# A change to a kernel

A Trainium2 kernel in Tile for eight cores. Each change is traced through the code before it is run; then its result is given, and at the end why.

## The inputs

From the reference program:

~~~python
kernel_name = 'mk_adj_resnorm_d1_adj_r2_447996'
_drawn_inputs = setup_float32
def setup_float32(seed: int=0):
    np.random.seed(seed)
    _w = jnp.asarray
    def _rec_inputs():
        import jax
        import jax.numpy as jnp
        _gk = jax.random.key(0)
        x = -0.0001538 + 1 * jax.random.normal(jax.random.fold_in(_gk, 1), (32, 256, 384), jnp.float32)
        _a = jax.random.bernoulli(jax.random.fold_in(_gk, 2), 0.03125, (32, 256, 256))
        _a = jnp.logical_or(_a, jnp.swapaxes(_a, -1, -2))
        _a = jnp.logical_or(_a, jnp.eye(256, dtype=bool))
        _af = _a.astype(jnp.float32)
        _af = _af * jax.random.uniform(jax.random.fold_in(_gk, 3), (32, 256, 256), jnp.float32, 0.05, 4.42607)
        adj = _af
        return (x, adj)
    x, adj = _rec_inputs()
    def _L0_gnn_setup():
        import jax, jax.numpy as jnp
        import numpy as np
        NUM_HEADS = 12
        HIDDEN = 384
        HEAD = HIDDEN // NUM_HEADS
        SCALE = HIDDEN ** (-0.5)
        key = jax.random.key(0)
        ks = jax.random.split(key, 8)
        B, N = (16, 256)
        std = HIDDEN ** (-0.5)
        return {'x': jax.random.normal(ks[0], (B, N, HIDDEN), dtype=jnp.float32), 'encoding_bias': jax.random.normal(ks[1], (B, N, N), dtype=jnp.float32), 'Wq': jax.random.normal(ks[2], (HIDDEN, HIDDEN), dtype=jnp.float32) * std, 'Wk': jax.random.normal(ks[3], (HIDDEN, HIDDEN), dtype=jnp.float32) * std, 'Wv': jax.random.normal(ks[4], (HIDDEN, HIDDEN), dtype=jnp.float32) * std, 'bv': jax.random.normal(ks[5], (HIDDEN,), dtype=jnp.float32) * 0.01, 'Wo': jax.random.normal(ks[6], (HIDDEN, HIDDEN), dtype=jnp.float32) * std, 'bo': jax.random.normal(ks[7], (HIDDEN,), dtype=jnp.float32) * 0.01}
    _L0_gnn_all = _L0_gnn_setup()
    _L0_gnn_in = {k: v for k, v in _L0_gnn_all.items() if k in ('Wq', 'Wk', 'Wv', 'bv', 'Wo', 'bo')}
    del _L0_gnn_all
    return {'x': x, 'adj': adj, 'L0_gnn_Wq': _L0_gnn_in['Wq'], 'L0_gnn_Wk': _L0_gnn_in['Wk'], 'L0_gnn_Wv': _L0_gnn_in['Wv'], 'L0_gnn_bv': _L0_gnn_in['bv'], 'L0_gnn_Wo': _L0_gnn_in['Wo'], 'L0_gnn_bo': _L0_gnn_in['bo']}
def setup_float32(seed=0):
    import zlib
    import numpy as np
    out = dict(_drawn_inputs(seed))
    spreads = {}
    factors = {'L0_gnn_bv': 5.199, 'L0_gnn_bo': 5.737}
    for name, (base, spread) in spreads.items():
        noise = np.random.default_rng([zlib.crc32(name.encode()), seed]).standard_normal(out[name].shape)
        drawn = base * np.exp(spread * noise) if base else spread * noise
        out[name] = jnp.asarray(drawn.astype(out[name].dtype))
    for name, factor in factors.items():
        out[name] = (out[name] * factor).astype(out[name].dtype)
    return out
def setup_inputs():
    return {k: jnp.asarray(v).astype(jnp.bfloat16) for k, v in setup_float32(0).items()}
~~~

## The kernel

This version passes the check below.

~~~python
import concourse.bass as bass
from concourse import mybir
from concourse.libnrt import (
    PhysicalAddress,
    get_dma_mask_from_physical,
    logical_to_physical_core_id,
)
from concourse.masks import make_identity
BF16 = mybir.dt.bfloat16
F32 = mybir.dt.float32
ALU = mybir.AluOpType
AF = mybir.ActivationFunctionType
ENG = mybir.EngineType
N_CORES = 8
B, N, H = 32, 256, 384
HEADS, HD = 12, 32
BPC = B // N_CORES
SCALE = H ** -0.5
EPS = 1e-5
def input_shard_spec():
    return {
        "x": (("core_a", "core_b", "hbm"), None, None),
        "adj": (("core_a", "core_b", "hbm"), None, None),
    }
def bcast(ap, shape):
    return ap.broadcast_to(shape)
def kernel(tc, ins, outs):
    nc = tc.nc
    x, adj, out = ins["x"], ins["adj"], outs[0]
    w_in = {k: ins["L0_gnn_W" + k] for k in "qkvo"}
    with (
        tc.sbuf_pool(name="const", bufs=1) as const,
        tc.sbuf_pool(name="work", bufs=3) as work,
        tc.sbuf_pool(name="small", bufs=4) as small,
        tc.psum_pool(name="ps_s", bufs=2) as ps_s,
        tc.psum_pool(name="ps_o", bufs=1) as ps_o,
        tc.psum_pool(name="ps_m", bufs=2) as ps_m,
    ):
        ident = const.tile([128, 128], BF16, name="ident")
        make_identity(nc, ident[:])
        mhalf = const.tile([128, 2], F32, name="mhalf")
        nc.gpsimd.memset(mhalf[:], -0.5)
        xs = const.tile([128, BPC, 2, H], BF16, name="xs")
        xb = const.tile([128, BPC, 2, H], BF16, name="xb")
        adjs = const.tile([128, BPC, 2, N], BF16, name="adjs")
        ws = {k: const.tile([128, 3, H], BF16, name="w" + k) for k in "qkvo"}
        bvb = const.tile([128, H], BF16, name="bvb")
        bob = const.tile([128, H], BF16, name="bob")
        nc.sync.dma_start(out=xs[:, 0], in_=x[0].rearrange("(p t) h -> p t h", t=2))
        nc.scalar.dma_start(out=ws["q"][:], in_=w_in["q"][:, :].rearrange("(o p) i -> p o i", p=128))
        nc.sync.dma_start(out=ws["k"][:], in_=w_in["k"][:, :].rearrange("(o p) i -> p o i", p=128))
        nc.scalar.dma_start(out=adjs[:], in_=adj[:, :, :].rearrange("b (p t) m -> p b t m", t=2))
        nc.sync.dma_start(out=ws["v"][:], in_=w_in["v"][:, :].rearrange("(o p) i -> p o i", p=128))
        nc.scalar.dma_start(out=xs[:, 1:], in_=x[1:, :, :].rearrange("b (p t) h -> p b t h", t=2))
        nc.sync.dma_start(out=ws["o"][:], in_=w_in["o"][:, :].rearrange("(o p) i -> p o i", p=128))
        nc.gpsimd.dma_start(out=bvb[:], in_=ins["L0_gnn_bv"][:].unsqueeze(0).broadcast_to([128, H]))
        nc.gpsimd.dma_start(out=bob[:], in_=ins["L0_gnn_bo"][:].unsqueeze(0).broadcast_to([128, H]))
        v1 = const.tile([128, BPC, 2, HEADS, HD + 1], BF16, name="v1")
        nc.gpsimd.memset(v1[:, :, :, :, HD : HD + 1], 1.0)
        xT = const.tile([128, BPC, 3, N], BF16, name="xT")
        wT = {k: const.tile([128, 3, H], BF16, name="wT" + k) for k in "qkvo"}
        E = const.tile([128, BPC, 2 * N], BF16, name="E")
        qk = const.tile([128, BPC, 3, 2, N], BF16, name="qk")
        every = [const.tile([128, N_CORES, 2 * H], BF16, name=f"every{b}") for b in range(BPC)]
        def transpose_w(k):
            for ic in range(3):
                pt = ps_m.tile([128, H], BF16, name="pm")
                for oc in range(3):
                    nc.tensor.transpose(
                        pt[:, oc * 128 : (oc + 1) * 128],
                        ws[k][:, oc, ic * 128 : (ic + 1) * 128],
                        ident[:],
                    )
                nc.any.tensor_copy(out=wT[k][:, ic, :], in_=pt[:])
        def transpose_x(b):
            pt = ps_m.tile([128, 3, N], BF16, name="pm")
            for ic in range(3):
                for t in range(2):
                    nc.tensor.transpose(
                        pt[:, ic, t * 128 : (t + 1) * 128],
                        xs[:, b, t, ic * 128 : (ic + 1) * 128],
                        ident[:],
                    )
            nc.vector.tensor_copy(out=xT[:, b], in_=pt[:])
        def adj_exp(b):
            pt = ps_m.tile([128, 2, 2, 128], BF16, name="pm")
            for s in range(2):
                for t in range(2):
                    nc.tensor.transpose(
                        pt[:, s, t, :],
                        adjs[:, b, t, :].rearrange("p (m s) -> p s m", s=2)[:, s, :],
                        ident[:],
                    )
            nc.scalar.activation(out=E[:, b, :], in_=pt[:].rearrange("p a b c -> p (a b c)"), func=AF.Exp)
        def project_qk(b, g):
            pq = ps_m.tile([128, 2, N], F32, name="pm")
            for i, k in enumerate("qk"):
                for ic in range(3):
                    nc.tensor.matmul(
                        pq[:, i, :],
                        lhsT=wT[k][:, ic, g * 128 : (g + 1) * 128],
                        rhs=xT[:, b, ic, :],
                        start=ic == 0,
                        stop=ic == 2,
                    )
            nc.vector.tensor_copy(out=qk[:, b, g], in_=pq[:])
        def project_v(b):
            for s in range(2):
                pv = ps_m.tile([128, H], F32, name="pm")
                for ic in range(3):
                    nc.tensor.matmul(
                        pv[:],
                        lhsT=xT[:, b, ic, s * 128 : (s + 1) * 128],
                        rhs=wT["v"][:, ic, :],
                        start=ic == 0,
                        stop=ic == 2,
                    )
                nc.vector.tensor_tensor(
                    out=v1[:, b, s, :, 0:HD],
                    in0=pv[:].rearrange("p (h d) -> p h d", d=HD),
                    in1=bvb[:].rearrange("p (h d) -> p h d", d=HD),
                    op=ALU.add,
                )
        def attend(b, po):
            for g in range(3):
                for hp in range(2):
                    s_ps = ps_s.tile([128, 2, 2, N], F32, name="s_ps")
                    for s in range(2):
                        for j2 in range(2):
                            j = hp * 2 + j2
                            r = slice(32 * j, 32 * j + 32)
                            nc.tensor.matmul(
                                s_ps[:, j2, s, :],
                                lhsT=qk[r, b, g, 1, s * 128 : (s + 1) * 128],
                                rhs=qk[r, b, g, 0, :],
                                start=True,
                                stop=True,
                                tile_position=(32 * j, 0),
                            )
                    p_sb = work.tile([128, 2, 2 * N], BF16, name="p_sb")
                    nc.scalar.activation(
                        out=p_sb[:], in_=s_ps[:].rearrange("p a b c -> p a (b c)"), func=AF.Exp, scale=SCALE
                    )
                    p_w = work.tile([128, 2, 2, N], BF16, name="p_w")
                    nc.vector.tensor_tensor(
                        out=p_w[:].rearrange("p a b c -> p a (b c)"),
                        in0=p_sb[:],
                        in1=E[:, b, :].unsqueeze(1).broadcast_to([128, 2, 2 * N]),
                        op=ALU.mult,
                    )
                    for j2 in range(2):
                        h = g * 4 + hp * 2 + j2
                        for t in range(2):
                            for s in range(2):
                                nc.tensor.matmul(
                                    po[t][:, h, :],
                                    lhsT=p_w[:, j2, s, t * 128 : (t + 1) * 128],
                                    rhs=v1[:, b, s, h, :],
                                    start=s == 0,
                                    stop=s == 1,
                                )
        def finish(b, po):
            on = work.tile([128, 2, H], BF16, name="on")
            pt = ps_m.tile([128, 3, 2, 128], BF16, name="pm")
            oT = work.tile([128, 3, 2, 128], BF16, name="oT")
            for t in range(2):
                rec = small.tile([128, HEADS, 1], F32, name="rec")
                nc.vector.reciprocal(out=rec[:], in_=po[t][:, :, HD : HD + 1])
                nc.vector.tensor_tensor(
                    out=on[:, t].rearrange("p (h d) -> p h d", d=HD),
                    in0=po[t][:, :, 0:HD],
                    in1=rec[:].broadcast_to([128, HEADS, HD]),
                    op=ALU.mult,
                )
                for c in range(3):
                    nc.tensor.transpose(pt[:, c, t, :], on[:, t, c * 128 : (c + 1) * 128], ident[:])
            nc.vector.tensor_copy(out=oT[:], in_=pt[:])
            res = const.tile([128, 2, H], BF16, name=f"res{b}")
            mv = small.tile([128, 2, 2], F32, name="mv")
            pys = []
            for t in range(2):
                py = ps_m.tile([128, H], F32, name="pm")
                pys.append(py)
                nc.tensor.matmul(py[:], lhsT=ident[:], rhs=xb[:, b, t, :], start=True, stop=False)
                for c in range(3):
                    nc.tensor.matmul(py[:], lhsT=oT[:, c, t, :], rhs=wT["o"][:, c, :], start=False, stop=c == 2)
                st = small.tile([128, 6], F32, name="st")
                nc.vector.bn_stats(out=st[:], in_=py[:])
                nc.vector.bn_aggr(out=mv[:, t, :], in_=st[:])
            veps = small.tile([128, 2], F32, name="veps")
            rstd = small.tile([128, 2], F32, name="rstd")
            nc.gpsimd.tensor_scalar(veps[:], mv[:, :, 1], EPS, None, ALU.add)
            nc.gpsimd.tensor_tensor(out=rstd[:], in0=veps[:], in1=mhalf[:], op=ALU.pow)
            for t in range(2):
                nc.vector.tensor_scalar(
                    res[:, t, :], pys[t][:], mv[:, t, 0:1], rstd[:, t : t + 1], ALU.subtract, ALU.mult
                )
            return res
        for k in "qkvo":
            transpose_w(k)
        for b in range(BPC):
            nc.gpsimd.tensor_tensor(
                out=xb[:, b], in0=xs[:, b], in1=bob[:].unsqueeze(1).broadcast_to([128, 2, H]), op=ALU.add
            )
        ress = []
        for b in range(BPC):
            transpose_x(b)
            adj_exp(b)
            for g in range(3):
                project_qk(b, g)
            project_v(b)
            po = [ps_o.tile([128, HEADS, HD + 1], F32, name=f"po{t}") for t in range(2)]
            attend(b, po)
            ress.append(finish(b, po))
        with tc.collective(
            replica_groups=[list(range(8))], shared_outs=[e[:] for e in every], sems=BPC
        ) as cc:
            for arm in tc.SwitchCoreId([ENG.Pool, ENG.SP], n=128):
                rank = arm.logical % 8
                dst = logical_to_physical_core_id(arm.logical - rank, arm.node_id_4, trn_type="TRN2")
                src = arm.pa.phys
                if rank:
                    pa = PhysicalAddress.from_phys(dst)
                    for b in range(BPC):
                        cc.remote_dma(
                            every[b][:, rank, :],
                            ress[b][:].rearrange("p t h -> p (t h)"),
                            remote_sem=cc.sems[b],
                            pid=pa.pnc,
                            routing_id=pa.rid,
                            dma_engine_mask=get_dma_mask_from_physical(src, dst),
                        )
                else:
                    cc.wait_entry_barrier(synchronizes=[e[:] for e in every])
                    inc = 0
                    for r in range(1, 8):
                        peer = logical_to_physical_core_id(arm.logical + r, arm.node_id_4, trn_type="TRN2")
                        inc += bin(get_dma_mask_from_physical(peer, dst)).count("1")
                    for b in range(BPC):
                        nc.sync.dma_start(
                            out=out[b].rearrange("(p t) h -> p t h", t=2), in_=ress[b][:]
                        )
                        cc.wait_inc(cc.sems[b], inc, acquire=[every[b][:]])
                        nc.sync.dma_start(
                            out=out[:, :, :].rearrange("(r b) (p t) h -> p r b (t h)", b=BPC, t=2)[:, 1:, b, :],
                            in_=every[b][:, 1:, :],
                        )
~~~

## The check

Each version is built for the chip and then run in the instruction-level simulator with its race detector on. The run must end, and the outputs must be finite and agree with the reference within bounds. A version can fail by a data race, a semaphore race, a deadlock, NaN or inf, wrong values, a read of memory that it has not written, or a refusal by the build. The simulator fills memory that was never written with NaN and refuses most reads of bytes that still belong to an earlier tile. Tile gives a tile its slot at its first write; tiles of one tag take their slots in the order in which the code first writes them, while other ready work may be reordered; a deadlock over slots is found when the kernel is built. The race detector takes semaphore waits and drains, with what follows from them, as order. Queue order serves between TensorE's matmuls and transposes, except in the row-tile case below; on another engine it does not order a compute instruction's write after an earlier compute instruction's read, whatever the distance. It also counts as data races, when nothing orders them, two engines on one PSUM bank and 32-partition quadrant, reads included; two matmuls from different row tiles of one tiling mode into one bank and quadrant; and two Pool instructions in which different Q7 cores both read or both write the same 16 partitions, the cores being counted from each operand's start partition. A wait on an engine's compute instruction covers its earlier compute instructions. Most reads of SBUF or PSUM bytes last written under another tensor's name are refused, padding included.

## Change 1, to the kernel above

~~~diff
--- before.py
+++ after.py
@@ -32,7 +32,7 @@
         tc.sbuf_pool(name="const", bufs=1) as const,
         tc.sbuf_pool(name="work", bufs=3) as work,
         tc.sbuf_pool(name="small", bufs=4) as small,
-        tc.psum_pool(name="ps_s", bufs=2) as ps_s,
+        tc.psum_pool(name="ps_s", bufs=1) as ps_s,
         tc.psum_pool(name="ps_o", bufs=1) as ps_o,
         tc.psum_pool(name="ps_m", bufs=2) as ps_m,
     ):
@@ -40,129 +40,142 @@
         make_identity(nc, ident[:])
         mhalf = const.tile([128, 2], F32, name="mhalf")
         nc.gpsimd.memset(mhalf[:], -0.5)
-        xs = const.tile([128, BPC, 2, H], BF16, name="xs")
-        xb = const.tile([128, BPC, 2, H], BF16, name="xb")
-        adjs = const.tile([128, BPC, 2, N], BF16, name="adjs")
-        ws = {k: const.tile([128, 3, H], BF16, name="w" + k) for k in "qkvo"}
+        xs = [const.tile([128, 2, H], BF16, name=f"xs{b}") for b in range(BPC)]
+        xb = [const.tile([128, 2, H], BF16, name=f"xb{b}") for b in range(BPC)]
+        adjs = [const.tile([128, 2, N], BF16, name=f"adjs{b}") for b in range(BPC)]
+        wn = {(k, o): const.tile([128, H], BF16, name=f"w{k}{o}") for k in "qkvo" for o in range(3)}
         bvb = const.tile([128, H], BF16, name="bvb")
         bob = const.tile([128, H], BF16, name="bob")
-        nc.sync.dma_start(out=xs[:, 0], in_=x[0].rearrange("(p t) h -> p t h", t=2))
-        nc.scalar.dma_start(out=ws["q"][:], in_=w_in["q"][:, :].rearrange("(o p) i -> p o i", p=128))
-        nc.sync.dma_start(out=ws["k"][:], in_=w_in["k"][:, :].rearrange("(o p) i -> p o i", p=128))
-        nc.scalar.dma_start(out=adjs[:], in_=adj[:, :, :].rearrange("b (p t) m -> p b t m", t=2))
-        nc.sync.dma_start(out=ws["v"][:], in_=w_in["v"][:, :].rearrange("(o p) i -> p o i", p=128))
-        nc.scalar.dma_start(out=xs[:, 1:], in_=x[1:, :, :].rearrange("b (p t) h -> p b t h", t=2))
-        nc.sync.dma_start(out=ws["o"][:], in_=w_in["o"][:, :].rearrange("(o p) i -> p o i", p=128))
+        def load_w(eng, k, o):
+            eng.dma_start(out=wn[k, o][:], in_=w_in[k][o * 128 : (o + 1) * 128, :])
+        def load_x(eng, b):
+            eng.dma_start(out=xs[b][:], in_=x[b].rearrange("(p t) h -> p t h", t=2))
+        def load_adj(eng, b):
+            eng.dma_start(out=adjs[b][:], in_=adj[b].rearrange("(p t) m -> p t m", t=2))
+        load_w(nc.sync, "q", 0)
+        load_x(nc.scalar, 0)
+        load_w(nc.sync, "k", 0)
+        load_adj(nc.scalar, 0)
+        load_w(nc.sync, "v", 0)
+        load_w(nc.scalar, "v", 1)
+        load_w(nc.sync, "v", 2)
         nc.gpsimd.dma_start(out=bvb[:], in_=ins["L0_gnn_bv"][:].unsqueeze(0).broadcast_to([128, H]))
+        load_w(nc.sync, "q", 1)
+        load_w(nc.sync, "k", 1)
+        load_w(nc.sync, "q", 2)
+        load_w(nc.sync, "k", 2)
+        load_x(nc.sync, 1)
+        load_adj(nc.sync, 1)
         nc.gpsimd.dma_start(out=bob[:], in_=ins["L0_gnn_bo"][:].unsqueeze(0).broadcast_to([128, H]))
-        v1 = const.tile([128, BPC, 2, HEADS, HD + 1], BF16, name="v1")
-        nc.gpsimd.memset(v1[:, :, :, :, HD : HD + 1], 1.0)
-        xT = const.tile([128, BPC, 3, N], BF16, name="xT")
-        wT = {k: const.tile([128, 3, H], BF16, name="wT" + k) for k in "qkvo"}
-        E = const.tile([128, BPC, 2 * N], BF16, name="E")
-        qk = const.tile([128, BPC, 3, 2, N], BF16, name="qk")
+        for o in range(3):
+            load_w(nc.sync, "o", o)
+        for b in range(2, BPC):
+            load_x(nc.sync, b)
+            load_adj(nc.sync, b)
+        v1 = [const.tile([128, 2, HEADS, HD + 1], BF16, name=f"v1{b}") for b in range(BPC)]
+        for b in range(BPC):
+            nc.gpsimd.memset(v1[b][:, :, :, HD : HD + 1], 1.0)
+        xT = [const.tile([128, 3, N], BF16, name=f"xT{b}") for b in range(BPC)]
+        wT = const.tile([128, 4, 3, H], BF16, name="wT")
+        E = [const.tile([128, 2 * N], BF16, name=f"E{b}") for b in range(BPC)]
+        qk = {(b, g): const.tile([128, 2, N], BF16, name=f"qk{b}{g}") for b in range(BPC) for g in range(3)}
         every = [const.tile([128, N_CORES, 2 * H], BF16, name=f"every{b}") for b in range(BPC)]
-        def transpose_w(k):
-            for ic in range(3):
-                pt = ps_m.tile([128, H], BF16, name="pm")
-                for oc in range(3):
-                    nc.tensor.transpose(
-                        pt[:, oc * 128 : (oc + 1) * 128],
-                        ws[k][:, oc, ic * 128 : (ic + 1) * 128],
-                        ident[:],
-                    )
-                nc.any.tensor_copy(out=wT[k][:, ic, :], in_=pt[:])
+        wslot = {k: i for i, k in enumerate("qkvo")}
+        def transpose_w(parts, copy):
+            pt = ps_m.tile([128, len(parts), 3, 128], BF16, name="pm")
+            for i, (k, o) in enumerate(parts):
+                for ic in range(3):
+                    nc.tensor.transpose(pt[:, i, ic, :], wn[k, o][:, ic * 128 : (ic + 1) * 128], ident[:])
+            for i, (k, o) in enumerate(parts):
+                copy(out=wT[:, wslot[k], :, o * 128 : (o + 1) * 128], in_=pt[:, i])
         def transpose_x(b):
             pt = ps_m.tile([128, 3, N], BF16, name="pm")
             for ic in range(3):
                 for t in range(2):
                     nc.tensor.transpose(
-                        pt[:, ic, t * 128 : (t + 1) * 128],
-                        xs[:, b, t, ic * 128 : (ic + 1) * 128],
-                        ident[:],
-                    )
-            nc.vector.tensor_copy(out=xT[:, b], in_=pt[:])
+                        pt[:, ic, t * 128 : (t + 1) * 128], xs[b][:, t, ic * 128 : (ic + 1) * 128], ident[:]
+                    )
+            nc.vector.tensor_copy(out=xT[b][:], in_=pt[:])
         def adj_exp(b):
             pt = ps_m.tile([128, 2, 2, 128], BF16, name="pm")
             for s in range(2):
                 for t in range(2):
                     nc.tensor.transpose(
                         pt[:, s, t, :],
-                        adjs[:, b, t, :].rearrange("p (m s) -> p s m", s=2)[:, s, :],
+                        adjs[b][:, t, :].rearrange("p (m s) -> p s m", s=2)[:, s, :],
                         ident[:],
                     )
-            nc.scalar.activation(out=E[:, b, :], in_=pt[:].rearrange("p a b c -> p (a b c)"), func=AF.Exp)
+            nc.scalar.activation(out=E[b][:], in_=pt[:].rearrange("p a b c -> p (a b c)"), func=AF.Exp)
         def project_qk(b, g):
             pq = ps_m.tile([128, 2, N], F32, name="pm")
-            for i, k in enumerate("qk"):
+            for i in range(2):
                 for ic in range(3):
                     nc.tensor.matmul(
                         pq[:, i, :],
-                        lhsT=wT[k][:, ic, g * 128 : (g + 1) * 128],
-                        rhs=xT[:, b, ic, :],
+                        lhsT=wT[:, i, ic, g * 128 : (g + 1) * 128],
+                        rhs=xT[b][:, ic, :],
                         start=ic == 0,
                         stop=ic == 2,
                     )
-            nc.vector.tensor_copy(out=qk[:, b, g], in_=pq[:])
-        def project_v(b):
+            nc.scalar.copy(out=qk[b, g][:], in_=pq[:])
+        def project_v(b, s):
+            pv = ps_m.tile([128, H], F32, name="pm")
+            for ic in range(3):
+                nc.tensor.matmul(
+                    pv[:],
+                    lhsT=xT[b][:, ic, s * 128 : (s + 1) * 128],
+                    rhs=wT[:, 2, ic, :],
+                    start=ic == 0,
+                    stop=ic == 2,
+                )
+            nc.vector.tensor_tensor(
+                out=v1[b][:, s, :, 0:HD],
+                in0=pv[:].rearrange("p (h d) -> p h d", d=HD),
+                in1=bvb[:].rearrange("p (h d) -> p h d", d=HD),
+                op=ALU.add,
+            )
+        def scores(b, g):
+            ss = [ps_s.tile([128, 2, 2, N], F32, name=f"s_ps{hp}") for hp in range(2)]
             for s in range(2):
-                pv = ps_m.tile([128, H], F32, name="pm")
-                for ic in range(3):
+                for j in range(4):
+                    r = slice(32 * j, 32 * j + 32)
                     nc.tensor.matmul(
-                        pv[:],
-                        lhsT=xT[:, b, ic, s * 128 : (s + 1) * 128],
-                        rhs=wT["v"][:, ic, :],
-                        start=ic == 0,
-                        stop=ic == 2,
-                    )
+                        ss[j // 2][:, j % 2, s, :],
+                        lhsT=qk[b, g][r, 1, s * 128 : (s + 1) * 128],
+                        rhs=qk[b, g][r, 0, :],
+                        start=True,
+                        stop=True,
+                        tile_position=(32 * j, 0),
+                    )
+            pws = []
+            for hp in range(2):
+                p_sb = work.tile([128, 2, 2 * N], BF16, name="p_sb")
+                nc.scalar.activation(
+                    out=p_sb[:], in_=ss[hp][:].rearrange("p a b c -> p a (b c)"), func=AF.Exp, scale=SCALE
+                )
+                p_w = work.tile([128, 2, 2, N], BF16, name="p_w", bufs=4)
                 nc.vector.tensor_tensor(
-                    out=v1[:, b, s, :, 0:HD],
-                    in0=pv[:].rearrange("p (h d) -> p h d", d=HD),
-                    in1=bvb[:].rearrange("p (h d) -> p h d", d=HD),
-                    op=ALU.add,
-                )
-        def attend(b, po):
-            for g in range(3):
-                for hp in range(2):
-                    s_ps = ps_s.tile([128, 2, 2, N], F32, name="s_ps")
+                    out=p_w[:].rearrange("p a b c -> p a (b c)"),
+                    in0=p_sb[:],
+                    in1=E[b][:].unsqueeze(1).broadcast_to([128, 2, 2 * N]),
+                    op=ALU.mult,
+                )
+                pws.append(p_w)
+            return pws
+        def attend(b, g, pws, po):
+            for j in range(4):
+                h = g * 4 + j
+                for t in range(2):
                     for s in range(2):
-                        for j2 in range(2):
-                            j = hp * 2 + j2
-                            r = slice(32 * j, 32 * j + 32)
-                            nc.tensor.matmul(
-                                s_ps[:, j2, s, :],
-                                lhsT=qk[r, b, g, 1, s * 128 : (s + 1) * 128],
-                                rhs=qk[r, b, g, 0, :],
-                                start=True,
-                                stop=True,
-                                tile_position=(32 * j, 0),
-                            )
-                    p_sb = work.tile([128, 2, 2 * N], BF16, name="p_sb")
-                    nc.scalar.activation(
-                        out=p_sb[:], in_=s_ps[:].rearrange("p a b c -> p a (b c)"), func=AF.Exp, scale=SCALE
-                    )
-                    p_w = work.tile([128, 2, 2, N], BF16, name="p_w")
-                    nc.vector.tensor_tensor(
-                        out=p_w[:].rearrange("p a b c -> p a (b c)"),
-                        in0=p_sb[:],
-                        in1=E[:, b, :].unsqueeze(1).broadcast_to([128, 2, 2 * N]),
-                        op=ALU.mult,
-                    )
-                    for j2 in range(2):
-                        h = g * 4 + hp * 2 + j2
-                        for t in range(2):
-                            for s in range(2):
-                                nc.tensor.matmul(
-                                    po[t][:, h, :],
-                                    lhsT=p_w[:, j2, s, t * 128 : (t + 1) * 128],
-                                    rhs=v1[:, b, s, h, :],
-                                    start=s == 0,
-                                    stop=s == 1,
-                                )
-        def finish(b, po):
-            on = work.tile([128, 2, H], BF16, name="on")
-            pt = ps_m.tile([128, 3, 2, 128], BF16, name="pm")
-            oT = work.tile([128, 3, 2, 128], BF16, name="oT")
+                        nc.tensor.matmul(
+                            po[t][:, h, :],
+                            lhsT=pws[j // 2][:, j % 2, s, t * 128 : (t + 1) * 128],
+                            rhs=v1[b][:, s, h, :],
+                            start=s == 0,
+                            stop=s == 1,
+                        )
+        def normalize(b, po):
+            on = work.tile([128, 2, H], BF16, name="on", bufs=2)
             for t in range(2):
                 rec = small.tile([128, HEADS, 1], F32, name="rec")
                 nc.vector.reciprocal(out=rec[:], in_=po[t][:, :, HD : HD + 1])
@@ -172,46 +185,82 @@
                     in1=rec[:].broadcast_to([128, HEADS, HD]),
                     op=ALU.mult,
                 )
+            return on
+        def transpose_o(on):
+            pt = ps_m.tile([128, 2, 3, 128], BF16, name="pm")
+            oT = work.tile([128, 2, 3, 128], BF16, name="oT", bufs=2)
+            for t in range(2):
                 for c in range(3):
-                    nc.tensor.transpose(pt[:, c, t, :], on[:, t, c * 128 : (c + 1) * 128], ident[:])
+                    nc.tensor.transpose(pt[:, t, c, :], on[:, t, c * 128 : (c + 1) * 128], ident[:])
             nc.vector.tensor_copy(out=oT[:], in_=pt[:])
-            res = const.tile([128, 2, H], BF16, name=f"res{b}")
-            mv = small.tile([128, 2, 2], F32, name="mv")
-            pys = []
-            for t in range(2):
-                py = ps_m.tile([128, H], F32, name="pm")
-                pys.append(py)
-                nc.tensor.matmul(py[:], lhsT=ident[:], rhs=xb[:, b, t, :], start=True, stop=False)
-                for c in range(3):
-                    nc.tensor.matmul(py[:], lhsT=oT[:, c, t, :], rhs=wT["o"][:, c, :], start=False, stop=c == 2)
-                st = small.tile([128, 6], F32, name="st")
-                nc.vector.bn_stats(out=st[:], in_=py[:])
-                nc.vector.bn_aggr(out=mv[:, t, :], in_=st[:])
-            veps = small.tile([128, 2], F32, name="veps")
-            rstd = small.tile([128, 2], F32, name="rstd")
-            nc.gpsimd.tensor_scalar(veps[:], mv[:, :, 1], EPS, None, ALU.add)
-            nc.gpsimd.tensor_tensor(out=rstd[:], in0=veps[:], in1=mhalf[:], op=ALU.pow)
-            for t in range(2):
-                nc.vector.tensor_scalar(
-                    res[:, t, :], pys[t][:], mv[:, t, 0:1], rstd[:, t : t + 1], ALU.subtract, ALU.mult
-                )
-            return res
-        for k in "qkvo":
-            transpose_w(k)
+            return oT
+        def output(b, t, oT, res):
+            py = ps_m.tile([128, H], F32, name="pm")
+            nc.tensor.matmul(py[:], lhsT=ident[:], rhs=xb[b][:, t, :], start=True, stop=False)
+            for c in range(3):
+                nc.tensor.matmul(py[:], lhsT=oT[:, t, c, :], rhs=wT[:, 3, c, :], start=False, stop=c == 2)
+            st = small.tile([128, 6], F32, name="st")
+            mv = small.tile([128, 2], F32, name="mv")
+            nc.vector.bn_stats(out=st[:], in_=py[:])
+            nc.vector.bn_aggr(out=mv[:], in_=st[:])
+            veps = small.tile([128, 1], F32, name="veps")
+            rstd = small.tile([128, 1], F32, name="rstd")
+            nmr = small.tile([128, 1], F32, name="nmr")
+            nc.gpsimd.tensor_scalar(veps[:], mv[:, 1:2], EPS, None, ALU.add)
+            nc.gpsimd.tensor_tensor(out=rstd[:], in0=veps[:], in1=mhalf[:, 0:1], op=ALU.pow)
+            nc.vector.scalar_tensor_tensor(
+                out=nmr[:], in0=mv[:, 0:1], scalar=-1.0, in1=rstd[:], op0=ALU.mult, op1=ALU.mult
+            )
+            nc.scalar.activation(out=res[:, t, :], in_=py[:], func=AF.Identity, bias=nmr[:], scale=rstd[:])
         for b in range(BPC):
             nc.gpsimd.tensor_tensor(
-                out=xb[:, b], in0=xs[:, b], in1=bob[:].unsqueeze(1).broadcast_to([128, 2, H]), op=ALU.add
+                out=xb[b][:], in0=xs[b][:], in1=bob[:].unsqueeze(1).broadcast_to([128, 2, H]), op=ALU.add
             )
-        ress = []
-        for b in range(BPC):
-            transpose_x(b)
-            adj_exp(b)
-            for g in range(3):
-                project_qk(b, g)
-            project_v(b)
-            po = [ps_o.tile([128, HEADS, HD + 1], F32, name=f"po{t}") for t in range(2)]
-            attend(b, po)
-            ress.append(finish(b, po))
+        ress = [const.tile([128, 2, H], BF16, name=f"res{b}") for b in range(BPC)]
+        steps = [(b, g) for b in range(BPC) for g in range(3)]
+        pos, pws, ons, oTs = {}, {}, {}, {}
+        vcopy, acopy = nc.vector.tensor_copy, nc.scalar.copy
+        with tc.manual_schedule(engines={ENG.PE}):
+            transpose_w([("q", 0), ("k", 0)], vcopy)
+            transpose_x(0)
+            project_qk(0, 0)
+            pws[0, 0] = scores(0, 0)
+            adj_exp(0)
+            transpose_w([("v", 0), ("v", 1)], vcopy)
+            transpose_w([("v", 2), ("q", 1)], vcopy)
+            transpose_w([("k", 1), ("q", 2)], acopy)
+            project_v(0, 0)
+            project_v(0, 1)
+            project_qk(0, 1)
+            transpose_w([("k", 2), ("o", 0)], acopy)
+            for i, (b, g) in enumerate(steps):
+                if g == 0:
+                    pos[b] = [ps_o.tile([128, HEADS, HD + 1], F32, name=f"po{t}") for t in range(2)]
+                if i + 1 < len(steps):
+                    nb = steps[i + 1]
+                    pws[nb] = scores(*nb)
+                if g == 0:
+                    if b == 0:
+                        project_qk(0, 2)
+                        transpose_w([("o", 1), ("o", 2)], acopy)
+                    if b + 1 < BPC:
+                        transpose_x(b + 1)
+                        adj_exp(b + 1)
+                    if b > 0:
+                        oTs[b - 1] = transpose_o(ons[b - 1])
+                elif b > 0:
+                    output(b - 1, g - 1, oTs[b - 1], ress[b - 1])
+                if g > 0 and b + 1 < BPC:
+                    project_v(b + 1, g - 1)
+                attend(b, g, pws.pop((b, g)), pos[b])
+                if b + 1 < BPC:
+                    project_qk(b + 1, g)
+                if g == 2:
+                    ons[b] = normalize(b, pos[b])
+            b = BPC - 1
+            oTs[b] = transpose_o(ons[b])
+            for t in range(2):
+                output(b, t, oTs[b], ress[b])
         with tc.collective(
             replica_groups=[list(range(8))], shared_outs=[e[:] for e in every], sems=BPC
         ) as cc:
~~~

### Trace

**1. The diff in order.**
- `ps_s` goes to bufs=1, with two tags later, `s_ps0` and `s_ps1`.
- `xs`, `xb`, `adjs`, `v1`, `xT`, `E` become per-batch tiles, `qk` per (b, g). Weights become twelve `wn[k, o]` tiles, and `wT` one tile `[128, 4, 3, H]`.
- Loads are split into 2-D pieces on the sync and scalar queues.
- `transpose_w` takes a list of parts and a copy function; the `qk` copy moves to ScalarE.
- `attend` splits into `scores` and `attend`; `p_w` gets bufs=4.
- `finish` splits into `normalize`, `transpose_o` and `output`. The last normalisation becomes an Identity activation with pointer scale and bias, through a new `nmr`.
- `manual_schedule` fixes the TensorE order of a software pipeline. The collective is unchanged.

**2. PSUM space.** `s_ps0` and `s_ps1` are 2·2·256·4 = 4096 B, two banks each: 4 banks. `po0` and `po1` are 12·33·4 = 1584 B, one bank each: 2. `pm` has at most 2048 B, two slots: 2. The sum is 8 of 8. The weight transposes use 2·3·128·2 = 1536 B, inside one bank. SBUF is still around 120 KiB of constants and work, dominated by `every` at 48 KiB.

**3. Do row tiles meet in one bank?** `ss[j // 2][:, j % 2, s, :]` has a j%2 stride of 2·256·4 = 2048 B. So j=0 and 1 own the two banks of `s_ps0`, and j=2 and 3 those of `s_ps1`. With one slot per tag, every later step puts the same j in the same bank. Both s halves of a bank come from one row tile. No other tile shares these banks. The row-tile question closes on `j % 2` being the outer axis.

**4. Do `start=True` groups damage each other?** The Trainium skill says a first matmul clears bits over the bank, not data. In `scores` each group is a single matmul. In `attend` s=0 and s=1 are adjacent for one (h, t), so no group is open when the next starts in that bank. `project_qk` finishes i=0 before i=1. Sums survive.

**5. Weight layout.** `wn[k, o]` holds rows o·128 onward of W. Transposing column block ic puts input features on partitions and output features along the free axis. The copy stores it at `wT[:, wslot[k], :, o * 128 : (o + 1) * 128]`, both sides `[128, 3, 128]`. `project_qk` reads `wT[:, i, ic, g * 128 : ...]`, slots 0 and 1 = q, k. V uses slot 2 and O slot 3. This equals the former layout.

**6. Is each part of `wT` written before its read?**
- `project_qk(0, 0)` needs q0, k0: the first call.
- `project_v(0, *)` needs v0, v1, v2: the next two calls.
- `project_qk(0, 1)` needs q1, k1: both traced before it.
- `project_qk(0, 2)` at step (0,0) needs q2 and k2: traced in the preamble.
- `output` first runs at step (1,1); o0 comes in the preamble, o1 and o2 at step (0,0).

All twelve parts appear once.

**7. Pipeline by hand.**
- Trip 0, (0,0): `scores(0, 1)` reads `qk[0, 1]`, projected before the loop. Then come `project_qk(0, 2)`, x and adj of batch 1, `attend(0, 0)`, `project_qk(1, 0)`.
- Trip 1: `scores(0, 2)` has its `qk`; `project_v(1, 0)`; `project_qk(1, 1)`.
- Trip 2: `scores(1, 0)` reads `qk[1, 0]` from trip 0 and `E1` from trip 0; `project_v(1, 1)`; `attend(0, 2)`; `project_qk(1, 2)`; `normalize(0)`.
- Trip 3: `scores(1, 1)`, `transpose_o(ons[0])`, `attend(1, 0)` with both v halves present.
- Trips 4 and 5 run `output(0, 0)` and `output(0, 1)`.
- Trip 11, (3,2): no further scores; `output(2, 1)`, `attend(3, 2)`, `normalize(3)`. The tail does batch 3.

Every read has its writer traced earlier.

**8. Can the fixed TensorE order deadlock on slots?** `scores(i+1)` needs the exponentials of step i. Those need `p_sb` slots (3), freed by the multiplications, which need `p_w`. Four `p_w` slots hold two steps; step i+1 needs those of step i−1, freed by `attend(i-1)`, which stands before `scores(i+1)`. At the start the multiplication of step 0 waits for `E0`, hence for `adj_exp(0)`, which stands after `scores(0, 0)` and before `scores(0, 1)`; that needs only a `pm` slot. No cycle there.

For `pm`, each tile's readers depend only on TensorE work already issued: a copy, an addition, the exponential of `adj_exp`, or the statistics chain of `output`. `po` of batch b+1 needs `normalize(b)`, which needs only `attend(b, 2)` and a free `on` slot of two, freed by `transpose_o`. `oT` has two slots, with outputs finishing a batch later. All `pm` and `s_ps` first writes are TensorE's in code order. The suspicion fails.

**9. Bank sharing between engines.** Could a copy of part 0 run while TensorE transposes part 1 of the same bank? Both transposes are traced before either copy, and Tile serialises same-bank accesses of two engines within a tensor. The same holds for `normalize` against `po[t]`, and for `bn_stats` then ACT on `py`. The ACT read of `ss[0]` beside TensorE writes to `ss[1]` touches other banks.

**10. Is the new normalisation right and legal?** `nmr` = (mean · −1) · rstd by `scalar_tensor_tensor`, all operands `[128, 1]` in SBUF from partition 0. ScalarE then gives rstd·y − mean·rstd, equal to (y − mean)·rstd. The skill gives ACTIVATE as func(scale·in + bias), with per-partition pointers allowed for both; bias and scale are fp32. `mv[:, 1:2]` is the variance, and `mhalf[:, 0:1]` matches `veps`. Every Pool operand starts at partition 0 and stays on its own cores. Input from PSUM and bf16 output to SBUF suit ScalarE.

**11. Layout of O and of the tokens.** `pt[:, t, c, :]`, `oT[:, t, c, :]` and `rhs=wT[:, 3, c, :]` agree. Tokens stay 2p+t, keys 2m+s. The ones column of each `v1[b]` is memset for all b. Each `res` gets t=0 and t=1 before the remote DMA reads it.

**12. Unseen lines.** How `manual_schedule` and a per-tile `bufs=` are implemented is not printed; nothing printed contradicts their use.

**13. Weighing.** No fault was found. The riskiest access is `scores(i+1)` rewriting the single-buffered score banks before `attend(i)`. It closes on `p_w` having `bufs=4` and on the exponentials depending only on earlier TensorE work; row tiles stay apart by `ss[j // 2][:, j % 2, s, :]`. The forecast is a pass.

Verdict before the run: it passes the check (chance of passing: 85 in 100).

### Result

The version read memory that it had not written, or went out of bounds.

~~~text
concourse.bass_interp.WorkerFailure: Worker process crashed during simulation: 1 (exit code 1), 2 (exit code 1), 3 (exit code 1), 4 (exit code 1), 5 (exit code 1), 6 (exit code 1), 7 (exit code 1), 8 (exit code 1)
Worker 1 raised RuntimeError: Attempt to read data for sbuf tensor E0_180 (id: 43) accessed memory that's uninitialized
(The other workers' errors are in this exception's `raised`, and on stderr.)
~~~

## Trying a fix

Worker 1 reports a read of unwritten bytes of the SBUF tensor `E0_180`, the tile `E[0]`; the errors of workers 2 to 8 are not printed. `scores(0, 0)` contains the multiplication with `in1=E[b][:]`. The change put `pws[0, 0] = scores(0, 0)` one line before `adj_exp(0)`, the only writer of `E[0]`. Tile derives a read-after-write wait from a write already traced, so this multiplication has none, and the later activation becomes a write after that read. Step 8 took it for a multiplication that waits for `E0`. The repair must trace the writer first. Swapping the two calls does so and leaves the pipeline alone. `adj_exp(b + 1)` runs at (b, 0), before `scores(b + 1, 0)` at (b, 2), so the other batches need nothing.

~~~diff
--- before.py
+++ after.py
@@ -225,6 +225,6 @@
             transpose_x(0)
             project_qk(0, 0)
+            adj_exp(0)
             pws[0, 0] = scores(0, 0)
-            adj_exp(0)
             transpose_w([("v", 0), ("v", 1)], vcopy)
             transpose_w([("v", 2), ("q", 1)], vcopy)
~~~

With `adj_exp(0)` traced first, the multiplication waits for the activation that fills all 512 columns of `E[0]`. The four transposes take a `pm` slot that the copy into `xT[0]` frees, and that copy needs only earlier TensorE work, so no slot cycle arises. PSUM stays at 8 banks and no tile is added. The reads of `wT`, `qk`, `v1` and `xb` have earlier writers. A fault hidden behind this early stop remains the main risk. Chance of passing: 90 in 100.

The patched version passed the check.

The pass confirms that `E[0]` now has its writer traced before the multiplication; the patched version was not run on a chip. The patch cures the fault. "leaves the pipeline alone" is too strong: in the fixed TensorE order the score matmuls of step (0, 0) now stand behind the four transposes of `adjs[0]`, though only the multiplication needs `E[0]`. That early place of the first scores is given up. No other place needs mending.

## Why change 1 failed

Tile takes dependencies from the access history of the traced code, so a read waits only for writes traced before it. Before the change each batch called `adj_exp(b)` ahead of `attend(b, po)`, which held the multiplication.

A chip would be harmed: by the code, the multiplication would take whatever bytes the `E[0]` slot held, giving wrong weights for batch 0, group 0 (not run).

The trace in hindsight. Step 8 went wrong. It states "At the start the multiplication of step 0 waits for `E0`, hence for `adj_exp(0)`, which stands after `scores(0, 0)`". It saw the inverted order and assumed that a read waits for a write traced later.

Step 7 has the same miss: it began at the loop, listed trips 0 to 5 and 11, and ended "Every read has its writer traced earlier", which the preamble contradicts. Step 6 walked that preamble for `wT` only. Listing for each preamble call the tiles it reads, `E[b]` among them, would have shown it.

Step 2's figure of around 120 KiB for constants and work is too low: by the shapes the constants alone come to about 118 KiB, and the four `work` tags add 20 KiB. The total still fits in SBUF, and the 48 KiB for the four `every` tiles is right: 4·8·768·2 = 49152 B. The PSUM sum of 8 banks and the row-tile assignment in step 3 stand.

To carry over. When a change reorders helper calls into a hand-made pipeline in Tile, list for each prologue call every tile it reads, side operands such as `E[b]` included, and find its writer on an earlier traced line; a writer traced later never satisfies the read.
